# On-chip production of the bf16 selector and identity constants through a staging area, and a compensated log1p in the softplus

A Trainium2 kernel in raw Bass, reviewed for correctness before it was run.

## The reference

~~~python
import numpy as np
import jax
import jax.numpy as jnp
def _softmax(x, axis=-1):
    return jax.nn.softmax(x, axis=axis)
def _gelu(x):
    return jax.nn.gelu(x, approximate=True)
def _silu(x):
    return jax.nn.silu(x)
def _sigmoid(x):
    return jax.nn.sigmoid(x)
def _layernorm(x, axis=-1, eps=1e-05):
    m = jnp.mean(x, axis=axis, keepdims=True)
    v = jnp.var(x, axis=axis, keepdims=True)
    return (x - m) / jnp.sqrt(v + eps)
def _scatter_add(tgt, idx, src, axis=0):
    return tgt.at[idx].add(src)
def _segment_sum(src, seg, n):
    return jax.ops.segment_sum(src, seg, n)
kernel_name = 'mk_prb_d1_jaxref_r8_4991f8'
def setup_inputs(seed: int=0):
    np.random.seed(seed)
    _w = jnp.asarray
    def _L0_attn_setup():
        import jax, jax.numpy as jnp
        import numpy as np
        D = 128
        N = 64
        EPS = 1e-06
        key = jax.random.key(seed)
        ks = jax.random.split(key, 10)
        sD = 1.0 / np.sqrt(D)
        sN = 1.0 / np.sqrt(N)
        x = jax.random.normal(ks[0], (8, 512, D), dtype=jnp.float32)
        A_log = jax.random.normal(ks[1], (N,), dtype=jnp.float32)
        WB = jax.random.uniform(ks[2], (N, D), jnp.float32, -sD, sD)
        bB = jax.random.uniform(ks[3], (N,), jnp.float32, -sD, sD)
        WC = jax.random.uniform(ks[4], (N, D), jnp.float32, -sD, sD)
        bC = jax.random.uniform(ks[5], (N,), jnp.float32, -sD, sD)
        Wd = jax.random.uniform(ks[6], (1, D), jnp.float32, -sD, sD)
        bd = jax.random.uniform(ks[7], (1,), jnp.float32, -sD, sD)
        Wo = jax.random.uniform(ks[8], (D, N), jnp.float32, -sN, sN)
        bo = jax.random.uniform(ks[9], (D,), jnp.float32, -sN, sN)
        return {'x': x, 'A_log': A_log, 'WB': WB, 'bB': bB, 'WC': WC, 'bC': bC, 'Wd': Wd, 'bd': bd, 'Wo': Wo, 'bo': bo}
    _L0_attn_in = _L0_attn_setup()
    def _L0_ffn_setup():
        import jax, jax.numpy as jnp
        import numpy as np
        from jax import lax
        DIM = 128
        INTER = 64
        N_EXPERTS = 16
        TOPK = 4
        ROUTE_SCALE = 2.5
        VOCAB = 4000
        def _silu_and_mul(gu):
            gate, up = jnp.split(gu, 2, axis=-1)
            return jax.nn.silu(gate) * up
        key = jax.random.key(seed)
        ks = jax.random.split(key, 8)
        x = jax.random.normal(ks[0], (2, 64, DIM), dtype=jnp.float32)
        input_ids = jax.random.randint(ks[1], (2, 64), 0, VOCAB)
        s = 0.02
        gate_w = jax.random.normal(ks[2], (N_EXPERTS, DIM), dtype=jnp.float32) * s
        gate_b = jax.random.normal(ks[3], (N_EXPERTS,), dtype=jnp.float32) * s
        w13 = jax.random.normal(ks[4], (N_EXPERTS, 2 * INTER, DIM), dtype=jnp.float32) * s
        w2 = jax.random.normal(ks[5], (N_EXPERTS, DIM, INTER), dtype=jnp.float32) * s
        w13_s = jax.random.normal(ks[6], (2 * INTER, DIM), dtype=jnp.float32) * s
        w2_s = jax.random.normal(ks[7], (DIM, INTER), dtype=jnp.float32) * s
        return {'x': x, 'input_ids': input_ids, 'gate_w': gate_w, 'gate_b': gate_b, 'w13': w13, 'w2': w2, 'w13_s': w13_s, 'w2_s': w2_s}
    _L0_ffn_in = _L0_ffn_setup()
    _d = {'L0_attn_x': _L0_attn_in['x'], 'L0_attn_A_log': _L0_attn_in['A_log'], 'L0_attn_WB': _L0_attn_in['WB'], 'L0_attn_bB': _L0_attn_in['bB'], 'L0_attn_WC': _L0_attn_in['WC'], 'L0_attn_bC': _L0_attn_in['bC'], 'L0_attn_Wd': _L0_attn_in['Wd'], 'L0_attn_bd': _L0_attn_in['bd'], 'L0_attn_Wo': _L0_attn_in['Wo'], 'L0_attn_bo': _L0_attn_in['bo'], 'L0_ffn_input_ids': _L0_ffn_in['input_ids'], 'L0_ffn_gate_w': _L0_ffn_in['gate_w'], 'L0_ffn_gate_b': _L0_ffn_in['gate_b'], 'L0_ffn_w13': _L0_ffn_in['w13'], 'L0_ffn_w2': _L0_ffn_in['w2'], 'L0_ffn_w13_s': _L0_ffn_in['w13_s'], 'L0_ffn_w2_s': _L0_ffn_in['w2_s']}
    _x0 = _d['L0_attn_x']
    _d['L0_attn_x'] = jax.random.normal(jax.random.fold_in(jax.random.key(seed), 1), (4, 512, 128), dtype=_x0.dtype)
    del _x0
    return _d
def reference(L0_attn_x, L0_attn_A_log, L0_attn_WB, L0_attn_bB, L0_attn_WC, L0_attn_bC, L0_attn_Wd, L0_attn_bd, L0_attn_Wo, L0_attn_bo, L0_ffn_input_ids, L0_ffn_gate_w, L0_ffn_gate_b, L0_ffn_w13, L0_ffn_w2, L0_ffn_w13_s, L0_ffn_w2_s):
    def _L0_attn_ref(x, A_log, WB, bB, WC, bC, Wd, bd, Wo, bo):
        import jax, jax.numpy as jnp
        import numpy as np
        D = 128
        N = 64
        EPS = 1e-06
        A = -jax.nn.softplus(A_log)
        B_t = jnp.einsum('bld,nd->bln', x, WB) + bB
        _C_proj = jnp.einsum('bld,nd->bln', x, WC) + bC
        Delta = jax.nn.softplus(jnp.einsum('bld,nd->bln', x, Wd) + bd)
        dA = jnp.exp(A * Delta)
        dB = (dA - 1.0) / (A + EPS) * B_t
        conv = jnp.cumprod(dA, axis=1)
        ones = jnp.ones_like(dA[:, :1, :])
        Ct = jnp.concatenate([ones, conv[:, :-1, :]], axis=1)
        z = dB / (Ct + EPS)
        s = jnp.cumsum(z, axis=1)
        X_state = Ct * s
        Y = jnp.einsum('bln,dn->bld', Ct * X_state, Wo) + bo
        return Y
    def _L0_ffn_ref(x, input_ids, gate_w, gate_b, w13, w2, w13_s, w2_s):
        import jax, jax.numpy as jnp
        import numpy as np
        from jax import lax
        DIM = 128
        INTER = 64
        N_EXPERTS = 16
        TOPK = 4
        ROUTE_SCALE = 2.5
        VOCAB = 4000
        def _silu_and_mul(gu):
            gate, up = jnp.split(gu, 2, axis=-1)
            return jax.nn.silu(gate) * up
        B, S, D = x.shape
        xt = x.reshape(-1, D)
        T = xt.shape[0]
        scores = jax.nn.sigmoid(xt.astype(jnp.float32) @ gate_w.T)
        biased = scores + gate_b
        _, idx = lax.top_k(biased, TOPK)
        w = jnp.take_along_axis(scores, idx, axis=-1)
        w = w / jnp.sum(w, axis=-1, keepdims=True)
        w = w * ROUTE_SCALE
        comb = jnp.zeros((T, N_EXPERTS), jnp.float32)
        comb = comb.at[jnp.arange(T)[:, None], idx].add(w)
        comb = comb.astype(x.dtype)
        def expert_body(y, args):
            w13_e, w2_e, c_e = args
            h = _silu_and_mul(xt @ w13_e.T)
            return (y + c_e[:, None] * (h @ w2_e.T), None)
        y, _ = lax.scan(expert_body, jnp.zeros_like(xt), (w13, w2, comb.T))
        y = y + _silu_and_mul(xt @ w13_s.T) @ w2_s.T
        return y.astype(x.dtype).reshape(B, S, D)
    x = L0_attn_x
    xn = _layernorm(x, axis=-1)
    x = x + _L0_attn_ref(xn, L0_attn_A_log, L0_attn_WB, L0_attn_bB, L0_attn_WC, L0_attn_bC, L0_attn_Wd, L0_attn_bd, L0_attn_Wo, L0_attn_bo) + _L0_ffn_ref(xn, L0_ffn_input_ids, L0_ffn_gate_w, L0_ffn_gate_b, L0_ffn_w13, L0_ffn_w2, L0_ffn_w13_s, L0_ffn_w2_s)
    return x
_drawn_inputs = setup_inputs
def setup_inputs(seed=0):
    import zlib
    import numpy as np
    out = dict(_drawn_inputs(seed))
    spreads = {}
    factors = {'L0_attn_A_log': 3.142,
     'L0_attn_bB': 8.0,
     'L0_attn_Wd': 5.953,
     'L0_ffn_gate_w': 8.0,
     'L0_ffn_gate_b': 8.0,
     'L0_ffn_w13': 8.0,
     'L0_ffn_w2': 8.0,
     'L0_ffn_w13_s': 8.0,
     'L0_ffn_w2_s': 8.0,
     'L0_attn_bo': 8.0}
    for name, (base, spread) in spreads.items():
        noise = np.random.default_rng([zlib.crc32(name.encode()), seed]).standard_normal(out[name].shape)
        drawn = base * np.exp(spread * noise) if base else spread * noise
        out[name] = jnp.asarray(drawn.astype(out[name].dtype))
    for name, factor in factors.items():
        out[name] = (out[name] * factor).astype(out[name].dtype)
    return out
~~~

## The kernel before

This version passed the check below.

~~~python
from contextlib import ExitStack
import numpy as np
import concourse.bass as bass
from concourse import mybir
F32 = mybir.dt.float32
F32R = mybir.dt.float32r
BF16 = mybir.dt.bfloat16
ALU = mybir.AluOpType
ACT = mybir.ActivationFunctionType
AX_X = mybir.AxisListType.X
P = 128
BATCH, SEQ, D = 4, 512, 128
STATES = 64
EXPERTS, INTER, TOPK = 16, 64, 4
ROUTE_SCALE = 2.5
ATTN_EPS, LN_EPS = 1e-6, 1e-5
TILE = SEQ
TILES = BATCH
SUB = TILE // P
BLOCKS = TILES * SUB
PAIRS = EXPERTS // 2
STEPS = PAIRS + 1
GROUPS = BATCH // 2
ROUTE = EXPERTS + 2
PARTS = 3
ROW = EXPERTS + 1
KSEL = PARTS * ROW
TAKEN = -3.0e38
FILLER = -2.0e38
WIDE = EXPERTS + 8 - TOPK
C_ROUTE = 0
C_UP = C_ROUTE + ROUTE
C_SHARED = C_UP + PAIRS * 256
C_B = C_SHARED + 256
C_DOWN = C_B + 256
C_TAIL = C_DOWN + PAIRS * 128
C_END = C_TAIL + 256
LOADS = [(0, C_UP + 256), (C_UP + 256, C_UP + 4 * 256), (C_UP + 4 * 256, C_DOWN), (C_DOWN, C_END)]
PIECES = [(0, C_UP + 256)] + [(C_UP + 256 * e, C_UP + 256 * (e + 1)) for e in range(1, PAIRS)] + [
    (C_SHARED, C_DOWN), (C_DOWN, C_DOWN + 512), (C_DOWN + 512, C_TAIL), (C_TAIL, C_END)]
V_ALOG, V_BB, V_BO, V_BD, V_GB = 0, 1, 2, 3, 4
V_END = V_GB + EXPERTS
SELECTORS = PAIRS + 2
SILU_BUFS = 3
V_BUFS = 14
H_BUFS = 3
SPLIT_BUFS = 4
LEAD = 2
def piece_of(column):
    return next(n for n, (a, b) in enumerate(PIECES) if a <= column < b)
def load_of(piece):
    return next(n for n, (a, b) in enumerate(LOADS) if a <= PIECES[piece][0] < b)
def make_plan():
    plan = [("stats", 0), ("split", 0), ("norm", 0), ("stats", 1), ("turn", 0), ("split", 1), ("stats", 2),
            ("up", 0), ("stats", 3), ("split", 2), ("norm", 1), ("up", 1), ("split", 3), ("turn", 1), ("norm", 2),
            ("logits", 0), ("up", 2), ("split", 4), ("norm", 3), ("turn", 2), ("logits", 1), ("up", 3), ("turn", 3),
            ("split", 5), ("split", 6), ("logits", 2), ("up", 4), ("logits", 3), ("up", 5), ("split", 7),
            ("route", 0), ("up", 6), ("route", 1), ("up", 7), ("route", 2), ("split", 8), ("up", 8), ("route", 3),
            ("up", 9), ("route", 4), ("split", 9), ("up", 10), ("route", 5), ("split", 10), ("split", 11),
            ("spread", 0)]
    attention = [[("delta", 0), ("delta", 1), ("decay", 0), ("bproj", 0), ("bproj", 1), ("attn", 0)]]
    attention += [[("attn", 1), ("attn", 2), ("attn", 3)], [("attn", 4), ("attn", 5), ("attn", 6)],
                  [("attn", 7)], [("attn", 8)]]
    attention += [[("attn", 10 + n)] for n in range(9)]
    down, cast = 0, 0
    total = TILES * STEPS
    for j in range(11, total + 1):
        if j < total:
            plan.append(("up", j))
        if attention:
            plan += attention.pop(0)
        upto = min(j - LEAD, (j - 10) * total // (total - 11)) if j < total else total
        while down < upto:
            while cast < min(total, down + 1 + LEAD) and (cast < j or j == total):
                plan.append(("cast", cast))
                cast += 1
            plan.append(("down", down))
            if down % STEPS == STEPS - 1:
                plan.append(("out", down // STEPS))
            down += 1
    assert not attention
    assert plan.index(("attn", 8)) < plan.index(("cast", 8)) and plan.index(("attn", 18)) < plan.index(("cast", 26))
    order = [x for x in plan if x[0] in ("up", "cast") and x[1] % STEPS < PAIRS]
    for n, (what, k) in enumerate(order):
        if what == "up":
            ahead = sum(1 for w_, _ in order[:n] if w_ == "up") - sum(1 for w_, _ in order[:n] if w_ == "cast")
            assert ahead < V_BUFS
    return plan
def build(nc, x_rows, x_cols, weights, vectors, sel, ident, ident16, out):
    plan = make_plan()
    with ExitStack() as ctx:
        def sb(name, shape, dt=F32):
            return ctx.enter_context(nc.sbuf_tensor(name, shape, dt))
        def sem(name):
            return ctx.enter_context(nc.semaphore(name))
        xr = sb("xr", [P, BLOCKS, D])
        xt = sb("xt", [P, BATCH * SEQ])
        w = sb("w", [P, C_END])
        wh = sb("wh", [P, C_END], F32R)
        wl = sb("wl", [P, C_END], F32R)
        vec = sb("vec", [P, V_END])
        sels = sb("sels", [KSEL, SELECTORS, P], BF16)
        idf = sb("idf", [P, P])
        idb = sb("idb", [P, P], BF16)
        stats = sb("stats", [P, BLOCKS, 6])
        moments = sb("moments", [P, BLOCKS, 2])
        var_eps = sb("var_eps", [P, BLOCKS])
        neg_mean = sb("neg_mean", [P, BLOCKS])
        minus_half = sb("minus_half", [P, SUB])
        rstd = sb("rstd", [P, BLOCKS])
        xn = sb("xn", [P, BLOCKS, D])
        xh = sb("xh", [P, BATCH * SEQ], F32R)
        xl = sb("xl", [P, BATCH * SEQ], F32R)
        zb = sb("zb", [P, BLOCKS + 1])
        zabs = sb("zabs", [P, BLOCKS + 1])
        zexp = sb("zexp", [P, BLOCKS + 1])
        zln = sb("zln", [P, BLOCKS + 1])
        softplus = sb("softplus", [P, BLOCKS + 1])
        a_neg = sb("a_neg", [P, 1])
        a_eps = sb("a_eps", [P, 1])
        a_rec = sb("a_rec", [P, 1])
        bb_rec = sb("bb_rec", [P, 1])
        lexp = sb("lexp", [P, BLOCKS, EXPERTS])
        lexp1 = sb("lexp1", [P, BLOCKS, EXPERTS])
        scores = sb("scores", [P, BLOCKS, EXPERTS])
        biased = sb("biased", [P, BLOCKS, WIDE])
        top8 = sb("top8", [P, BLOCKS, 8])
        marked = sb("marked", [P, BLOCKS, WIDE])
        chosen = sb("chosen", [P, BLOCKS, EXPERTS])
        picked = sb("picked", [P, BLOCKS, EXPERTS])
        total = sb("total", [P, BLOCKS])
        total_rec = sb("total_rec", [P, BLOCKS])
        routed = sb("routed", [P, BLOCKS, ROW])
        rest1 = sb("rest1", [P, BLOCKS, ROW])
        rest2 = sb("rest2", [P, BLOCKS, ROW])
        routed16 = sb("routed16", [P, BLOCKS, PARTS, ROW], BF16)
        routed_t = sb("routed_t", [KSEL, BATCH * SEQ], BF16)
        silu = sb("silu", [P, SILU_BUFS, TILE])
        v = sb("v", [P, V_BUFS, TILE])
        h = sb("h", [P, H_BUFS, TILE])
        hh = sb("hh", [P, SPLIT_BUFS, TILE], F32R)
        hl = sb("hl", [P, SPLIT_BUFS, TILE], F32R)
        tail = sb("tail", [P, TILES, TILE])
        ones = sb("ones", [P, TILE])
        zeros = sb("zeros", [P, TILE])
        da = sb("da", [P, GROUPS, TILE])
        ct = sb("ct", [P, GROUPS, TILE + 1])
        ct_eps = sb("ct_eps", [P, GROUPS, TILE])
        ct_rec = sb("ct_rec", [P, GROUPS, TILE])
        bs = sb("bs", [P, GROUPS, TILE])
        db = sb("db", [P, GROUPS, TILE])
        z, s, state = ct_eps, da, bs
        y = sb("y", [P, 2, TILE])
        def bank(name):
            return ctx.enter_context(nc.psum_tensor(name, [P, TILE], F32))
        gate_ps = [bank("gate0"), bank("gate1")]
        up_ps = [bank("up0"), bank("up1")]
        cast_ps = bank("cast")
        y_ps = [bank("y0"), bank("y1")]
        misc_ps = bank("misc")
        turn_ps = [y_ps[0], y_ps[1], cast_ps, y_ps[0]]
        logits = misc_ps[:, 0:BLOCKS * ROUTE].rearrange("p (q r) -> p q r", r=ROUTE)
        spread_ps = [y_ps[1], misc_ps]
        pair_ps = [y_ps[1], misc_ps]
        x_in = [sem(f"x_in{b}") for b in range(TILES)]
        w_in = [sem(f"w_in{n}") for n in range(len(LOADS))]
        const_in = sem("const_in")
        xt_in = sem("xt_in")
        filled = sem("filled")
        var_done = sem("var_done")
        rstd_done = sem("rstd_done")
        norm_done = sem("norm_done")
        norm_pool = sem("norm_pool")
        turned = sem("turned")
        xh_done = sem("xh_done")
        xl_done = sem("xl_done")
        wh_done = sem("wh_done")
        wl_done = sem("wl_done")
        logits_done = sem("logits_done")
        zb_done = sem("zb_done")
        exp_done = sem("exp_done")
        act_step = sem("act_step")
        dve_step = sem("dve_step")
        pool_step = sem("pool_step")
        routed_done = sem("routed_done")
        spread_done = sem("spread_done")
        routed_t_done = sem("routed_t_done")
        delta_done = sem("delta_done")
        da_done = sem("da_done")
        b_done = sem("b_done")
        bs_done = sem("bs_done")
        ct_done = sem("ct_done")
        ct_eps_done = sem("ct_eps_done")
        db_done = sem("db_done")
        rec_done = sem("rec_done")
        z_done = sem("z_done")
        s_done = sem("s_done")
        state_done = sem("state_done")
        attn_done = sem("attn_done")
        up_done = sem("up_done")
        silu_done = sem("silu_done")
        v_done = sem("v_done")
        cast_done = sem("cast_done")
        h_done = sem("h_done")
        hh_done = sem("hh_done")
        hl_done = sem("hl_done")
        down_done = sem("down_done")
        y_done = sem("y_done")
        y_out = [sem("y_out0"), sem("y_out1")]
        block = ctx.enter_context(nc.Block())
        def pairs_before(k):
            return k // STEPS * PAIRS + min(k % STEPS, PAIRS)
        def cols(b):
            return slice(b * TILE, (b + 1) * TILE)
        def shared_half(b):
            return slice(64, 128) if b % 2 == 0 else slice(0, 64)
        def attn_half(b):
            return slice(0, 64) if b % 2 == 0 else slice(64, 128)
        @block.sync
        def _(sp):
            sp.dma_start(xr[:, 0:SUB, :], x_rows[:, 0:SUB, :]).then_inc(x_in[0], 16)
            for b in range(1, TILES):
                sp.dma_start(xr[:, b * SUB:(b + 1) * SUB, :],
                             x_rows[:, b * SUB:(b + 1) * SUB, :]).then_inc(x_in[b], 16)
                if b == 1:
                    sp.dma_start(vec[:], vectors).then_inc(const_in, 16)
                    sp.dma_start(sels[:], sel).then_inc(const_in, 16)
                    sp.dma_start(idb[:], ident16).then_inc(const_in, 16)
            sp.dma_start(xt[:], x_cols).then_inc(xt_in, 16)
            for b in range(TILES):
                sp.wait_ge(y_done, b + 1)
                sp.dma_start(out[:, cols(b)], y[:, b % 2, :]).then_inc(y_out[b % 2], 16)
            for n in range(2):
                sp.wait_ge(y_out[n], 16 * TILES // 2)
        @block.gpsimd
        def _(pool):
            steps = [0]
            def link(ins):
                steps[0] += 1
                ins.then_inc(pool_step, 1)
                pool.wait_ge(pool_step, steps[0])
            pool.memset(minus_half[:], -0.5).then_inc(filled, 1)
            pool.memset(ones[:], 1.0).then_inc(filled, 1)
            pool.memset(zeros[:], 0.0).then_inc(filled, 1)
            pool.memset(ct[:, :, 0:1], 1.0).then_inc(filled, 1)
            pool.memset(biased[:, :, EXPERTS:WIDE], FILLER).then_inc(filled, 1)
            pool.wait_ge(filled, 5)
            for what, n in plan:
                if what == "stats":
                    q = slice(n * SUB, (n + 1) * SUB)
                    pool.wait_ge(var_done, n + 1)
                    pool.tensor_tensor(rstd[:, q], var_eps[:, q], minus_half[:], ALU.pow).then_inc(rstd_done, 1)
                if what == "norm" and n > 0:
                    pool.wait_ge(rstd_done, n + 1)
                    for q in range(n * SUB, (n + 1) * SUB):
                        last = pool.tensor_scalar(xn[:, q, :], xr[:, q, :], neg_mean[:, q:q + 1],
                                                  rstd[:, q:q + 1], ALU.add, ALU.mult)
                    last.then_inc(norm_pool, 1)
                if what == "split":
                    a, b = PIECES[n]
                    pool.wait_ge(wh_done, n + 1)
                    pool.tensor_tensor(wl[:, a:b], w[:, a:b], wh[:, a:b].bitcast(F32),
                                       ALU.subtract).then_inc(wl_done, 1)
                if what == "attn" and n % 10 == 1:
                    g = n // 10
                    pool.wait_ge(ct_done, g + 1)
                    pool.tensor_scalar(ct_eps[:, g, :], ct[:, g, 0:TILE], ATTN_EPS, 1.0, ALU.add,
                                       ALU.mult).then_inc(ct_eps_done, 1)
                if what == "attn" and n % 10 == 6:
                    g = n // 10
                    pool.wait_ge(rec_done, 4 * (g + 1))
                    pool.wait_ge(db_done, g + 1)
                    pool.tensor_tensor(z[:, g, :], db[:, g, :], ct_rec[:, g, :], ALU.mult).then_inc(z_done, 1)
                if what == "attn" and n % 10 == 7:
                    g = n // 10
                    pool.wait_ge(s_done, g + 1)
                    pool.tensor_tensor(state[:, g, :], ct[:, g, 0:TILE], s[:, g, :],
                                       ALU.mult).then_inc(state_done, 1)
                if what == "cast":
                    b, e = divmod(n, STEPS)
                    pool.wait_ge(hh_done, n + 1)
                    if n >= SPLIT_BUFS:
                        pool.wait_ge(down_done, n - SPLIT_BUFS + 1)
                    src = h[:, pairs_before(n) % H_BUFS, :] if e < PAIRS else tail[:, b, :]
                    pool.tensor_tensor(hl[:, n % SPLIT_BUFS, :], src, hh[:, n % SPLIT_BUFS, :].bitcast(F32),
                                       ALU.subtract).then_inc(hl_done, 1)
        @block.scalar
        def _(act):
            steps = [0]
            def link(ins):
                steps[0] += 1
                ins.then_inc(act_step, 1)
                act.wait_ge(act_step, steps[0])
            for n, (a, b) in enumerate(LOADS):
                act.dma_start(w[:, a:b], weights[:, a:b]).then_inc(w_in[n], 16)
                if n == 0:
                    act.dma_start(idf[:], ident).then_inc(const_in, 16)
            act.preload_act_table_set("silu_and_others")
            for what, n in plan:
                if what == "split":
                    a, b = PIECES[n]
                    act.wait_ge(w_in[load_of(n)], 16)
                    act.activation(wh[:, a:b], w[:, a:b], ACT.Copy).then_inc(wh_done, 1)
                if what == "turn":
                    act.wait_ge(turned, n + 1)
                    act.activation(xh[:, cols(n)], turn_ps[n][:], ACT.Copy).then_inc(xh_done, 1)
                if what == "route" and n == 0:
                    act.preload_act_table_set("natural_log_exp_and_others")
                    act.wait_ge(zb_done, 1)
                    act.activation(lexp[:], logits[:, :, 0:EXPERTS], ACT.Exp, scale=-1.0).then_inc(exp_done, 1)
                    link(act.activation(zabs[:], zb[:], ACT.Abs))
                    link(act.activation(zexp[:], zabs[:], ACT.Exp, scale=-1.0))
                    act.activation(zln[:], zexp[:], ACT.Ln, bias=1.0).then_inc(exp_done, 1)
                    act.preload_act_table_set("silu_and_others")
                if what == "spread":
                    for m in range(2):
                        act.wait_ge(spread_done, m + 1)
                        act.activation(routed_t[:, 2 * m * TILE:(2 * m + 2) * TILE],
                                       spread_ps[m][:].bitcast(BF16)[0:KSEL, :], ACT.Copy).then_inc(routed_t_done, 1)
                if what == "decay":
                    act.preload_act_table_set("natural_log_exp_and_others")
                    act.wait_ge(routed_done, 2)
                    for g in range(GROUPS):
                        act.wait_ge(delta_done, g + 1)
                        act.activation(da[:, g, :], pair_ps[g][:], ACT.Exp, scale=a_neg[:, 0:1]).then_inc(da_done, 1)
                    act.preload_act_table_set("silu_and_others")
                if what == "bproj":
                    act.wait_ge(b_done, n + 1)
                    act.activation(bs[:, n, :], pair_ps[n][:], ACT.Identity, bias=bb_rec[:, 0:1],
                                   scale=a_rec[:, 0:1]).then_inc(bs_done, 1)
                if what == "up":
                    b, e = divmod(n, STEPS)
                    act.wait_ge(up_done, n + 1)
                    if n >= SILU_BUFS:
                        act.wait_ge(v_done, n - SILU_BUFS + 1)
                    if e < PAIRS:
                        act.activation(silu[:, n % SILU_BUFS, :], gate_ps[n % 2][:], ACT.Silu).then_inc(silu_done, 1)
                    else:
                        act.activation(silu[shared_half(b), n % SILU_BUFS, :], gate_ps[n % 2][attn_half(b), :],
                                       ACT.Silu).then_inc(silu_done, 1)
                if what == "cast":
                    b, e = divmod(n, STEPS)
                    if e < PAIRS:
                        act.wait_ge(h_done, pairs_before(n) + 1)
                    else:
                        act.wait_ge(v_done, n + 1)
                        act.wait_ge(attn_done, b + 1)
                    if n >= SPLIT_BUFS:
                        act.wait_ge(down_done, n - SPLIT_BUFS + 1)
                    src = h[:, pairs_before(n) % H_BUFS, :] if e < PAIRS else tail[:, b, :]
                    act.activation(hh[:, n % SPLIT_BUFS, :], src, ACT.Copy).then_inc(hh_done, 1)
        @block.vector
        def _(dve):
            steps = [0]
            def link(ins):
                steps[0] += 1
                ins.then_inc(dve_step, 1)
                dve.wait_ge(dve_step, steps[0])
            for what, n in plan:
                if what == "stats":
                    dve.wait_ge(x_in[n], 16)
                    qs = range(n * SUB, (n + 1) * SUB)
                    for q in qs:
                        last = dve.bn_stats(stats[:, q, :], xr[:, q, :])
                    link(last)
                    for q in qs:
                        last = dve.bn_aggr(moments[:, q, :], stats[:, q, :])
                    link(last)
                    dve.tensor_scalar(neg_mean[:, qs.start:qs.stop], moments[:, qs.start:qs.stop, 0], -1.0, None,
                                      ALU.mult)
                    dve.tensor_scalar(var_eps[:, qs.start:qs.stop], moments[:, qs.start:qs.stop, 1], LN_EPS, None,
                                      ALU.add).then_inc(var_done, 1)
                if what == "norm" and n == 0:
                    dve.wait_ge(rstd_done, 1)
                    dve.wait_ge(var_done, 1)
                    for q in range(SUB):
                        last = dve.tensor_scalar(xn[:, q, :], xr[:, q, :], neg_mean[:, q:q + 1],
                                                 rstd[:, q:q + 1], ALU.add, ALU.mult)
                    last.then_inc(norm_done, 1)
                if what == "turn":
                    dve.wait_ge(xh_done, n + 1)
                    dve.tensor_tensor(xl[:, cols(n)], turn_ps[n][:], xh[:, cols(n)].bitcast(F32),
                                      ALU.subtract).then_inc(xl_done, 1)
                if what == "route" and n == 0:
                    dve.wait_ge(const_in, 64)
                    dve.wait_ge(logits_done, TILES)
                    dve.wait_ge(filled, 5)
                    dve.tensor_copy(zb[:, BLOCKS:BLOCKS + 1], vec[:, V_ALOG:V_ALOG + 1])
                    dve.tensor_scalar(zb[:, 0:BLOCKS], logits[:, :, EXPERTS], vec[:, V_BD:V_BD + 1], None,
                                      ALU.add).then_inc(zb_done, 1)
                if what == "route" and n == 1:
                    dve.wait_ge(exp_done, 1)
                    link(dve.tensor_scalar(lexp1[:], lexp[:], 1.0, None, ALU.add))
                    link(dve.reciprocal(scores[:], lexp1[:]))
                    link(dve.tensor_tensor(biased[:, :, 0:EXPERTS], scores[:],
                                           vec[:, None, V_GB:V_END].to_broadcast([P, BLOCKS, EXPERTS]), ALU.add))
                if what == "route" and n == 2:
                    for q in range(BLOCKS):
                        last = dve.max(top8[:, q, :], biased[:, q, 0:EXPERTS])
                    link(last)
                    link(dve.memset(top8[:, :, TOPK:8], FILLER))
                if what == "route" and n == 3:
                    for q in range(BLOCKS):
                        last = dve.match_replace(marked[:, q, :], top8[:, q, :], biased[:, q, :], TAKEN)
                    link(last)
                    link(dve.tensor_tensor(chosen[:], marked[:, :, 0:EXPERTS], biased[:, :, 0:EXPERTS],
                                           ALU.not_equal))
                if what == "route" and n == 4:
                    link(dve.tensor_tensor(picked[:], scores[:], chosen[:], ALU.mult))
                    link(dve.tensor_reduce(total[:], picked[:], AX_X, ALU.add))
                    link(dve.reciprocal(total_rec[:], total[:]))
                    link(dve.scalar_tensor_tensor(out=routed[:, :, 0:EXPERTS], in0=picked[:], scalar=ROUTE_SCALE,
                                                  in1=total_rec[:, :, None].to_broadcast([P, BLOCKS, EXPERTS]),
                                                  op0=ALU.mult, op1=ALU.mult))
                    dve.wait_ge(exp_done, 2)
                    link(dve.scalar_tensor_tensor(out=softplus[:], in0=zb[:], scalar=0.0, in1=zln[:], op0=ALU.max,
                                                  op1=ALU.add))
                    link(dve.tensor_copy(routed[:, :, EXPERTS], softplus[:, 0:BLOCKS]))
                if what == "route" and n == 5:
                    link(dve.tensor_copy(routed16[:, :, 0, :], routed[:]))
                    link(dve.tensor_tensor(rest1[:], routed[:], routed16[:, :, 0, :], ALU.subtract))
                    link(dve.tensor_copy(routed16[:, :, 1, :], rest1[:]))
                    link(dve.tensor_tensor(rest2[:], rest1[:], routed16[:, :, 1, :], ALU.subtract))
                    dve.tensor_copy(routed16[:, :, 2, :], rest2[:]).then_inc(routed_done, 1)
                    link(dve.tensor_scalar(a_neg[:], softplus[:, BLOCKS:BLOCKS + 1], -1.0, None, ALU.mult))
                    link(dve.tensor_scalar(a_eps[:], a_neg[:], ATTN_EPS, None, ALU.add))
                    link(dve.reciprocal(a_rec[:], a_eps[:]))
                    dve.tensor_tensor(bb_rec[:], vec[:, V_BB:V_BB + 1], a_rec[:], ALU.mult).then_inc(routed_done, 1)
                if what == "attn":
                    g, part = divmod(n, 10)
                    if part == 0:
                        dve.wait_ge(da_done, g + 1)
                        dve.tensor_tensor_scan(ct[:, g, 1:TILE + 1], da[:, g, :], zeros[:], 1.0, ALU.mult,
                                               ALU.add).then_inc(ct_done, 1)
                    if part == 1:
                        dve.wait_ge(bs_done, g + 1)
                        dve.scalar_tensor_tensor(out=db[:, g, :], in0=da[:, g, :], scalar=1.0, in1=bs[:, g, :],
                                                 op0=ALU.subtract, op1=ALU.mult).then_inc(db_done, 1)
                    if 2 <= part < 6:
                        c = slice((part - 2) * P, (part - 1) * P)
                        dve.wait_ge(ct_eps_done, g + 1)
                        dve.reciprocal(ct_rec[:, g, c], ct_eps[:, g, c]).then_inc(rec_done, 1)
                    if part == 7:
                        dve.wait_ge(z_done, g + 1)
                        dve.tensor_tensor_scan(s[:, g, :], ones[:], z[:, g, :], 0.0, ALU.mult,
                                               ALU.add).then_inc(s_done, 1)
                    if part == 8:
                        dve.wait_ge(state_done, g + 1)
                        for b in (2 * g, 2 * g + 1):
                            half = attn_half(b)
                            dve.tensor_tensor(tail[half, b, :], ct[half, g, 0:TILE], state[half, g, :],
                                              ALU.mult).then_inc(attn_done, 1)
                if what == "up":
                    b, e = divmod(n, STEPS)
                    dve.wait_ge(silu_done, n + 1)
                    if e < PAIRS:
                        dve.tensor_tensor(v[:, pairs_before(n) % V_BUFS, :], silu[:, n % SILU_BUFS, :],
                                          up_ps[n % 2][:], ALU.mult).then_inc(v_done, 1)
                    else:
                        half = shared_half(b)
                        dve.tensor_tensor(tail[half, b, :], silu[half, n % SILU_BUFS, :], gate_ps[n % 2][half, :],
                                          ALU.mult).then_inc(v_done, 1)
                if what == "cast" and n % STEPS < PAIRS:
                    i = pairs_before(n)
                    dve.wait_ge(cast_done, i + 1)
                    dve.wait_ge(v_done, n + 1)
                    if i >= H_BUFS:
                        k = next(k for k in range(n) if pairs_before(k) == i - H_BUFS and k % STEPS < PAIRS)
                        dve.wait_ge(hl_done, k + 1)
                    dve.tensor_tensor(h[:, i % H_BUFS, :], v[:, i % V_BUFS, :], cast_ps[:],
                                      ALU.mult).then_inc(h_done, 1)
                if what == "out":
                    dve.wait_ge(down_done, STEPS * (n + 1))
                    dve.wait_ge(xt_in, 16)
                    if n >= 2:
                        dve.wait_ge(y_out[n % 2], 16 * (n // 2))
                    dve.scalar_tensor_tensor(out=y[:, n % 2, :], in0=y_ps[n % 2][:], scalar=vec[:, V_BO:V_BO + 1],
                                             in1=xt[:, cols(n)], op0=ALU.add, op1=ALU.add).then_inc(y_done, 1)
        @block.tensor
        def _(pe):
            def product(dst, column, width, moving, first=True, last=True, lo_moving=None):
                h_, l_ = wh[:, column:column + width], wl[:, column:column + width]
                pe.matmul(dst, h_, moving, start=first, stop=False)
                pe.matmul(dst, l_, moving, start=False, stop=False)
                return pe.matmul(dst, h_, lo_moving, start=False, stop=last)
            for what, n in plan:
                if what == "turn":
                    if n == 0:
                        pe.wait_ge(const_in, 64)
                        pe.wait_ge(norm_done, 1)
                    else:
                        pe.wait_ge(norm_pool, n)
                    if n == 3:
                        pe.wait_ge(xl_done, 1)
                    for q in range(SUB):
                        last = pe.transpose(turn_ps[n][:, q * P:(q + 1) * P], xn[:, n * SUB + q, :], idf[:])
                    last.then_inc(turned, 1)
                if what == "logits":
                    pe.wait_ge(xl_done, n + 1)
                    pe.wait_ge(wl_done, 1)
                    r = slice(C_ROUTE, C_ROUTE + ROUTE)
                    for q in range(n * SUB, (n + 1) * SUB):
                        t = slice(q * P, (q + 1) * P)
                        pe.matmul(logits[:, q, :], xh[:, t], wh[:, r], start=True, stop=False)
                        pe.matmul(logits[:, q, :], xl[:, t], wh[:, r], start=False, stop=False)
                        last = pe.matmul(logits[:, q, :], xh[:, t], wl[:, r], start=False, stop=True)
                    last.then_inc(logits_done, 1)
                if what == "spread":
                    pe.wait_ge(routed_done, 1)
                    pe.wait_ge(xl_done, 2)
                    for m in range(2):
                        for q in range(BLOCKS // 2):
                            last = pe.transpose(spread_ps[m][:].bitcast(BF16)[0:KSEL, q * P:(q + 1) * P],
                                                routed16[:, m * BLOCKS // 2 + q, :, :].rearrange("p a r -> p (a r)"),
                                                idb[:])
                        last.then_inc(spread_done, 1)
                if what == "delta":
                    pe.wait_ge(routed_t_done, 2)
                    pe.matmul(pair_ps[n][:], sels[:, PAIRS, :], routed_t[:, cols(2 * n)], start=True, stop=False)
                    pe.matmul(pair_ps[n][:], sels[:, PAIRS + 1, :], routed_t[:, cols(2 * n + 1)], start=False,
                              stop=True).then_inc(delta_done, 1)
                if what == "bproj":
                    pe.wait_ge(da_done, n + 1)
                    pe.wait_ge(wl_done, piece_of(C_B) + 1)
                    for m in range(2):
                        c = cols(2 * n + m)
                        last = product(pair_ps[n][:], C_B + m * P, P, xh[:, c], first=m == 0, last=m == 1,
                                       lo_moving=xl[:, c])
                    last.then_inc(b_done, 1)
                if what == "up":
                    b, e = divmod(n, STEPS)
                    c = cols(b)
                    pe.wait_ge(xl_done, b + 1)
                    if n >= 2:
                        pe.wait_ge(v_done, n - 1)
                    if e < PAIRS:
                        pe.wait_ge(wl_done, piece_of(C_UP + 256 * e) + 1)
                        product(gate_ps[n % 2][:], C_UP + 256 * e, P, xh[:, c], lo_moving=xl[:, c])
                        last = product(up_ps[n % 2][:], C_UP + 256 * e + P, P, xh[:, c], lo_moving=xl[:, c])
                    else:
                        pe.wait_ge(wl_done, piece_of(C_SHARED) + 1)
                        last = product(gate_ps[n % 2][:], C_SHARED + (b % 2) * P, P, xh[:, c], lo_moving=xl[:, c])
                    last.then_inc(up_done, 1)
                if what == "cast" and n % STEPS < PAIRS:
                    b, e = divmod(n, STEPS)
                    i = pairs_before(n)
                    pe.wait_ge(routed_t_done, 2)
                    pe.wait_ge(xl_done, 3)
                    if i:
                        pe.wait_ge(h_done, i)
                    pe.matmul(cast_ps[:], sels[:, e, :], routed_t[:, cols(b)], start=True,
                              stop=True).then_inc(cast_done, 1)
                if what == "down":
                    b, e = divmod(n, STEPS)
                    pe.wait_ge(hl_done, n + 1)
                    if e == 0:
                        pe.wait_ge(wl_done, len(PIECES))
                        if b == 0:
                            pe.wait_ge(xl_done, 4)
                        if b == 1:
                            pe.wait_ge(bs_done, 1)
                        if b >= 2:
                            pe.wait_ge(y_done, b - 1)
                    column = C_DOWN + P * e if e < PAIRS else C_TAIL + P * (b % 2)
                    product(y_ps[b % 2][:], column, P, hh[:, n % SPLIT_BUFS, :], first=e == 0, last=e == PAIRS,
                            lo_moving=hl[:, n % SPLIT_BUFS, :]).then_inc(down_done, 1)
def layouts(a):
    zero = np.zeros((P, STATES), np.float32)
    x = a["L0_attn_x"].reshape(BATCH * SEQ, D)
    w13, w2 = a["L0_ffn_w13"], a["L0_ffn_w2"]
    gate_up = w13.reshape(PAIRS, 2, 2, INTER, D).transpose(4, 0, 2, 1, 3).reshape(D, PAIRS * 256)
    down = w2.reshape(PAIRS, 2, D, INTER).transpose(1, 3, 0, 2).reshape(P, PAIRS * D)
    gate_s, up_s = a["L0_ffn_w13_s"][:INTER].T, a["L0_ffn_w13_s"][INTER:].T
    wb, wo, w2_s, wd = a["L0_attn_WB"].T, a["L0_attn_Wo"].T, a["L0_ffn_w2_s"].T, a["L0_attn_Wd"].T
    weights = np.concatenate([
        a["L0_ffn_gate_w"].T, wd, wd, gate_up, gate_s, up_s, up_s, gate_s, wb, zero, zero, wb, down,
        np.concatenate([wo, w2_s]), np.concatenate([w2_s, wo])], axis=1)
    vectors = np.concatenate([
        np.tile(a["L0_attn_A_log"], 2)[:, None], np.tile(a["L0_attn_bB"], 2)[:, None], a["L0_attn_bo"][:, None],
        np.tile(a["L0_attn_bd"], P)[:, None], np.tile(a["L0_ffn_gate_b"][None, :], (P, 1))], axis=1)
    import ml_dtypes
    sel = np.zeros((KSEL, SELECTORS, P), np.float32)
    for part in range(PARTS):
        for e in range(EXPERTS):
            sel[part * ROW + e, e // 2, (e % 2) * INTER:(e % 2 + 1) * INTER] = 1
        sel[part * ROW + EXPERTS, PAIRS, 0:STATES] = 1
        sel[part * ROW + EXPERTS, PAIRS + 1, STATES:P] = 1
    return {
        "x_rows": x.reshape(BLOCKS, P, D).transpose(1, 0, 2),
        "x_cols": x.T,
        "weights": weights,
        "vectors": vectors,
        "sel": sel.astype(ml_dtypes.bfloat16),
        "ident": np.eye(P, dtype=np.float32),
        "ident16": np.eye(P, dtype=np.float32).astype(ml_dtypes.bfloat16),
    }
def kernel(**inputs):
    import concourse.bacc as bacc
    from concourse.bass_utils import run_bass_kernel_spmd
    arrays = {k: np.ascontiguousarray(v) for k, v in layouts({k: np.asarray(v) for k, v in inputs.items()}).items()}
    nc = bacc.Bacc("TRN2", target_bir_lowering=False, num_devices=1)
    args = [nc.dram_tensor(k, v.shape, mybir.dt.from_np(v.dtype), kind="ExternalInput").ap()
            for k, v in arrays.items()]
    out = nc.dram_tensor("out", (D, BATCH * SEQ), F32, kind="ExternalOutput").ap()
    build(nc, *args, out)
    result = run_bass_kernel_spmd(nc, [arrays], core_ids=[0]).results[0]["out"]
    return np.ascontiguousarray(result.T).reshape(BATCH, SEQ, D)
~~~

## The change

The kernel stops taking bf16 constants from DRAM. The selector matrix now arrives in float32, is staged in the `tail` buffer before that buffer has its real use, and ScalarE casts it into `sels`; `idb` is cast from the float32 identity already on chip. A new plan step `("consts", 0)` and a semaphore `consts_done` order these casts. The softplus also gains a correction that restores the bits lost when 1 + exp(-|z|) is rounded before the logarithm.

~~~diff
--- before.py
+++ after.py
@@ -53,9 +53,9 @@
 def make_plan():
     plan = [("stats", 0), ("split", 0), ("norm", 0), ("stats", 1), ("turn", 0), ("split", 1), ("stats", 2),
             ("up", 0), ("stats", 3), ("split", 2), ("norm", 1), ("up", 1), ("split", 3), ("turn", 1), ("norm", 2),
             ("logits", 0), ("up", 2), ("split", 4), ("norm", 3), ("turn", 2), ("logits", 1), ("up", 3), ("turn", 3),
-            ("split", 5), ("split", 6), ("logits", 2), ("up", 4), ("logits", 3), ("up", 5), ("split", 7),
+            ("split", 5), ("split", 6), ("logits", 2), ("up", 4), ("logits", 3), ("up", 5), ("split", 7), ("consts", 0),
             ("route", 0), ("up", 6), ("route", 1), ("up", 7), ("route", 2), ("split", 8), ("up", 8), ("route", 3),
             ("up", 9), ("route", 4), ("split", 9), ("up", 10), ("route", 5), ("split", 10), ("split", 11),
             ("spread", 0)]
     attention = [[("delta", 0), ("delta", 1), ("decay", 0), ("bproj", 0), ("bproj", 1), ("attn", 0)]]
@@ -85,9 +85,9 @@
         if what == "up":
             ahead = sum(1 for w_, _ in order[:n] if w_ == "up") - sum(1 for w_, _ in order[:n] if w_ == "cast")
             assert ahead < V_BUFS
     return plan
-def build(nc, x_rows, x_cols, weights, vectors, sel, ident, ident16, out):
+def build(nc, x_rows, x_cols, weights, vectors, sel, ident, out):
     plan = make_plan()
     with ExitStack() as ctx:
         def sb(name, shape, dt=F32):
             return ctx.enter_context(nc.sbuf_tensor(name, shape, dt))
@@ -113,9 +113,14 @@
         xl = sb("xl", [P, BATCH * SEQ], F32R)
         zb = sb("zb", [P, BLOCKS + 1])
         zabs = sb("zabs", [P, BLOCKS + 1])
         zexp = sb("zexp", [P, BLOCKS + 1])
+        zexp1 = sb("zexp1", [P, BLOCKS + 1])
+        zexp1_rec = sb("zexp1_rec", [P, BLOCKS + 1])
+        zlost = sb("zlost", [P, BLOCKS + 1])
+        zfix = sb("zfix", [P, BLOCKS + 1])
         zln = sb("zln", [P, BLOCKS + 1])
+        zlog1p = sb("zlog1p", [P, BLOCKS + 1])
         softplus = sb("softplus", [P, BLOCKS + 1])
         a_neg = sb("a_neg", [P, 1])
         a_eps = sb("a_eps", [P, 1])
         a_rec = sb("a_rec", [P, 1])
@@ -140,8 +145,10 @@
         h = sb("h", [P, H_BUFS, TILE])
         hh = sb("hh", [P, SPLIT_BUFS, TILE], F32R)
         hl = sb("hl", [P, SPLIT_BUFS, TILE], F32R)
         tail = sb("tail", [P, TILES, TILE])
+        sels_in = tail[0:KSEL, 0:3, :].rearrange("k t n -> k (t n)")[:, 0:SELECTORS * P].rearrange(
+            "k (s n) -> k s n", s=SELECTORS)
         ones = sb("ones", [P, TILE])
         zeros = sb("zeros", [P, TILE])
         da = sb("da", [P, GROUPS, TILE])
         ct = sb("ct", [P, GROUPS, TILE + 1])
@@ -161,8 +168,9 @@
         turn_ps = [y_ps[0], y_ps[1], cast_ps, y_ps[0]]
         logits = misc_ps[:, 0:BLOCKS * ROUTE].rearrange("p (q r) -> p q r", r=ROUTE)
         spread_ps = [y_ps[1], misc_ps]
         pair_ps = [y_ps[1], misc_ps]
+        consts_done = sem("consts_done")
         x_in = [sem(f"x_in{b}") for b in range(TILES)]
         w_in = [sem(f"w_in{n}") for n in range(len(LOADS))]
         const_in = sem("const_in")
         xt_in = sem("xt_in")
@@ -223,10 +231,9 @@
                 sp.dma_start(xr[:, b * SUB:(b + 1) * SUB, :],
                              x_rows[:, b * SUB:(b + 1) * SUB, :]).then_inc(x_in[b], 16)
                 if b == 1:
                     sp.dma_start(vec[:], vectors).then_inc(const_in, 16)
-                    sp.dma_start(sels[:], sel).then_inc(const_in, 16)
-                    sp.dma_start(idb[:], ident16).then_inc(const_in, 16)
+                    sp.dma_start(sels_in, sel).then_inc(const_in, 16)
             sp.dma_start(xt[:], x_cols).then_inc(xt_in, 16)
             for b in range(TILES):
                 sp.wait_ge(y_done, b + 1)
                 sp.dma_start(out[:, cols(b)], y[:, b % 2, :]).then_inc(y_out[b % 2], 16)
@@ -300,8 +307,12 @@
                 if what == "split":
                     a, b = PIECES[n]
                     act.wait_ge(w_in[load_of(n)], 16)
                     act.activation(wh[:, a:b], w[:, a:b], ACT.Copy).then_inc(wh_done, 1)
+                if what == "consts":
+                    act.wait_ge(const_in, 48)
+                    act.activation(sels[:], sels_in, ACT.Copy).then_inc(consts_done, 1)
+                    act.activation(idb[:], idf[:], ACT.Copy).then_inc(consts_done, 1)
                 if what == "turn":
                     act.wait_ge(turned, n + 1)
                     act.activation(xh[:, cols(n)], turn_ps[n][:], ACT.Copy).then_inc(xh_done, 1)
                 if what == "route" and n == 0:
@@ -381,9 +392,9 @@
                     dve.wait_ge(xh_done, n + 1)
                     dve.tensor_tensor(xl[:, cols(n)], turn_ps[n][:], xh[:, cols(n)].bitcast(F32),
                                       ALU.subtract).then_inc(xl_done, 1)
                 if what == "route" and n == 0:
-                    dve.wait_ge(const_in, 64)
+                    dve.wait_ge(const_in, 48)
                     dve.wait_ge(logits_done, TILES)
                     dve.wait_ge(filled, 5)
                     dve.tensor_copy(zb[:, BLOCKS:BLOCKS + 1], vec[:, V_ALOG:V_ALOG + 1])
                     dve.tensor_scalar(zb[:, 0:BLOCKS], logits[:, :, EXPERTS], vec[:, V_BD:V_BD + 1], None,
@@ -412,9 +423,15 @@
                     link(dve.scalar_tensor_tensor(out=routed[:, :, 0:EXPERTS], in0=picked[:], scalar=ROUTE_SCALE,
                                                   in1=total_rec[:, :, None].to_broadcast([P, BLOCKS, EXPERTS]),
                                                   op0=ALU.mult, op1=ALU.mult))
                     dve.wait_ge(exp_done, 2)
-                    link(dve.scalar_tensor_tensor(out=softplus[:], in0=zb[:], scalar=0.0, in1=zln[:], op0=ALU.max,
+                    link(dve.tensor_scalar(zexp1[:], zexp[:], 1.0, None, ALU.add))
+                    link(dve.scalar_tensor_tensor(out=zlost[:], in0=zexp1[:], scalar=1.0, in1=zexp[:],
+                                                  op0=ALU.subtract, op1=ALU.subtract))
+                    link(dve.reciprocal(zexp1_rec[:], zexp1[:]))
+                    link(dve.tensor_tensor(zfix[:], zlost[:], zexp1_rec[:], ALU.mult))
+                    link(dve.tensor_tensor(zlog1p[:], zln[:], zfix[:], ALU.subtract))
+                    link(dve.scalar_tensor_tensor(out=softplus[:], in0=zb[:], scalar=0.0, in1=zlog1p[:], op0=ALU.max,
                                                   op1=ALU.add))
                     link(dve.tensor_copy(routed[:, :, EXPERTS], softplus[:, 0:BLOCKS]))
                 if what == "route" and n == 5:
                     link(dve.tensor_copy(routed16[:, :, 0, :], routed[:]))
@@ -447,8 +464,9 @@
                     if part == 8:
                         dve.wait_ge(state_done, g + 1)
                         for b in (2 * g, 2 * g + 1):
                             half = attn_half(b)
+                            dve.wait_ge(consts_done, 1)
                             dve.tensor_tensor(tail[half, b, :], ct[half, g, 0:TILE], state[half, g, :],
                                               ALU.mult).then_inc(attn_done, 1)
                 if what == "up":
                     b, e = divmod(n, STEPS)
@@ -457,8 +475,9 @@
                         dve.tensor_tensor(v[:, pairs_before(n) % V_BUFS, :], silu[:, n % SILU_BUFS, :],
                                           up_ps[n % 2][:], ALU.mult).then_inc(v_done, 1)
                     else:
                         half = shared_half(b)
+                        dve.wait_ge(consts_done, 1)
                         dve.tensor_tensor(tail[half, b, :], silu[half, n % SILU_BUFS, :], gate_ps[n % 2][half, :],
                                           ALU.mult).then_inc(v_done, 1)
                 if what == "cast" and n % STEPS < PAIRS:
                     i = pairs_before(n)
@@ -485,9 +504,9 @@
                 return pe.matmul(dst, h_, lo_moving, start=False, stop=last)
             for what, n in plan:
                 if what == "turn":
                     if n == 0:
-                        pe.wait_ge(const_in, 64)
+                        pe.wait_ge(const_in, 48)
                         pe.wait_ge(norm_done, 1)
                     else:
                         pe.wait_ge(norm_pool, n)
                     if n == 3:
@@ -505,8 +524,9 @@
                         pe.matmul(logits[:, q, :], xl[:, t], wh[:, r], start=False, stop=False)
                         last = pe.matmul(logits[:, q, :], xh[:, t], wl[:, r], start=False, stop=True)
                     last.then_inc(logits_done, 1)
                 if what == "spread":
+                    pe.wait_ge(consts_done, 2)
                     pe.wait_ge(routed_done, 1)
                     pe.wait_ge(xl_done, 2)
                     for m in range(2):
                         for q in range(BLOCKS // 2):
@@ -577,9 +597,8 @@
         np.concatenate([wo, w2_s]), np.concatenate([w2_s, wo])], axis=1)
     vectors = np.concatenate([
         np.tile(a["L0_attn_A_log"], 2)[:, None], np.tile(a["L0_attn_bB"], 2)[:, None], a["L0_attn_bo"][:, None],
         np.tile(a["L0_attn_bd"], P)[:, None], np.tile(a["L0_ffn_gate_b"][None, :], (P, 1))], axis=1)
-    import ml_dtypes
     sel = np.zeros((KSEL, SELECTORS, P), np.float32)
     for part in range(PARTS):
         for e in range(EXPERTS):
             sel[part * ROW + e, e // 2, (e % 2) * INTER:(e % 2 + 1) * INTER] = 1
@@ -589,11 +608,10 @@
         "x_rows": x.reshape(BLOCKS, P, D).transpose(1, 0, 2),
         "x_cols": x.T,
         "weights": weights,
         "vectors": vectors,
-        "sel": sel.astype(ml_dtypes.bfloat16),
+        "sel": sel,
         "ident": np.eye(P, dtype=np.float32),
-        "ident16": np.eye(P, dtype=np.float32).astype(ml_dtypes.bfloat16),
     }
 def kernel(**inputs):
     import concourse.bacc as bacc
     from concourse.bass_utils import run_bass_kernel_spmd
~~~

## The check

The check is the build for the chip, then a run in the instruction-level simulator with its race detector on. The run must end, and the outputs must be finite and agree with the reference within bounds. The ways it can end:

A. it passes
B. a data race: two accesses to the same memory (SBUF, PSUM or DRAM) that nothing orders, a PSUM bank conflict among them
C. a semaphore race: a wait that different increments can meet, or an increment or clear that is not ordered with a wait and can change what the wait sees
D. deadlock or hang: instructions wait on each other for ever, whether the build finds the cycle, the simulator stops, or the run times out
E. NaN or inf turns up in an output or on the way
F. wrong values: finite, but they differ from the reference by more than the check allows
G. a read of memory that was never written or still holds another tile's data, or an access out of bounds
H. the build refuses the kernel: no space, an operand or instruction that the hardware rules do not allow, or a check of the builder such as low-precision accumulation
I. the chip stops the program with an error

## The review, before the run

**Staging in `tail` (riskiest place).** `sels_in` covers partitions 0 to 50 and the first 10 × 128 = 1280 of 3 × 512 = 1536 floats. The SP DMA writes all of it, so the cast reads no unwritten bytes. The reader is `act.activation(sels[:], sels_in, ACT.Copy)`, behind `act.wait_ge(const_in, 48)`.

The later writers of `tail` are both on VectorE: the shared-expert product in "up" and the product in attention part 8. Each now stands behind `dve.wait_ge(consts_done, 1)`. That covers the write after the cast's read and, through ACT's wait, the write after the DMA. The first such writer is `("up", 8)`, which uses partitions 64:128 and does not even overlap; the first overlapping one comes later behind the same wait. Readers of `tail` in "cast" wait on `v_done` and `attn_done`, and both halves of each batch are rewritten by then.

**`const_in` count.** Three DMAs remain: `vec`, `sels_in` and `idf`, so 48 is the full sum. All waits, in ACT consts, DVE route 0 and PE turn 0, use 48. No wait asks for a partial sum across the two queues, and no 64 is left over.

**`consts_done`.** It has two increments, both from ACT in program order: 1 after `sels`, 2 after `idb`. DVE needs only the first, because only that one reads `tail`. PE waits for 2 in "spread", ahead of the `idb` transposes. The selector matmuls in "delta" and "cast" follow "spread" in PE's order, so that one wait covers them.

**Deadlock.** ACT reaches "consts" after `("split", 7)` and waits there only for DMAs issued at the start without any wait. It comes before ACT's route 0, and DVE's first wait on it comes at `("up", 8)`. No cycle forms. The other engines ignore the new plan entry, and the assertions in `make_plan` compare only other entries.

**Softplus reads.** DVE reads `zexp` after `dve.wait_ge(exp_done, 2)`. The second increment is on the `zln` activation, and ACT passed `link` on `zexp` before it, so `zexp` has landed. Each new DVE step is wrapped in `link`, which closes the same-engine read-after-write hazard.

**Numerics.** With w = fl(1+u), `zlost` = (w−1)−u, and ln(w) − zlost/w is the right first-order log1p. For u below half an ulp, w = 1, ln is 0 and the result is u. The Trainium skill, "ScalarE: Activation LUTs", says scale and bias form one rounded multiply-add, so the logarithm's argument equals `zexp1`. Even if a simulator kept more digits, the extra error is at most about 6e-8 absolute, the order the earlier version tolerated. The reciprocal input lies in [1, 2], so no inf arises. Zeros and ones are exact in bf16.

**Shapes and dtypes.** `sel` is (51, 10, 128) float32 into a float32 view of that shape, so the SP DMA casts nothing. The Trainium skill, "DMA: Bandwidth & Descriptors", ties casting DMAs to GpSimd, and none is needed here. The merge of `t` and `n` is contiguous, and the partition comes only from the first dimension. The dict order in `layouts` matches the new `build` signature, and no use of `ml_dtypes` or `ident16` remains.

**Space.** The earlier tensors sum to 207,364 bytes per partition. Five new 68-byte tensors make 207,704, against about 212,992 usable by the Trainium skill, "SBUF — State Buffer". Padding of a few dozen bytes per tensor still fits.

**PSUM.** No bank assignment changed. `misc_ps` is rewritten in "spread" only after `routed_done`, which follows `exp_done` and the DVE reads. `y_ps` and `cast_ps` keep their `xl_done` and `bs_done` waits.

Least trust goes to the reuse of `tail` as a staging buffer, but both kinds of writer carry the wait.

A 0.91, B 0.03, C 0.01, D 0.01, E 0.005, F 0.015, G 0.005, H 0.01, I 0.005.

Forecast: A.

## The result

The version passed the check.

## Which parts matter

Each of these was run through the same check:

- the change without its part at lines 385 to 451 (from `dve.wait_ge(const_in, 64)`) of the kernel before: deadlocked ("DeadlockException: Deadlock detected! / simulate(): machine quiescent with 19 timeline(s) still parked — deadlock: /   core 0 I-1070: parked on SemWait { wait: SyncWait { sync_type: semaphore, id: 144, ant_name: Some("v_done"), wait_mode: sem_ge_imm, wait_value: Some(7), wait_reg: None }, receive_overhead_ns: 12 }")
- the change without its part at lines 461 to 489 (from `dve.tensor_tensor(tail[half, b, :], silu[half, n % SILU_BUFS, :], gate`) of the kernel before: deadlocked ("DeadlockException: Deadlock detected! / simulate(): machine quiescent with 39 timeline(s) still parked — deadlock: /   core 0 I-100: parked on DeviceAcquire { device: Engine { engine: Pool, component: WAIT_STAGE }, role: OTHER, parts: DeviceParts { mask: 65535, mode: 0 } }")

## Why

**The change alters the `const_in` count, and all its waits had to follow.** Of the old four DMAs one went, that of the bf16 identity, and the selector's now lands in `sels_in`. What remains is `vec`, `sels_in` and `idf`, so the sum is 3 × 16 = 48. ScalarE in "consts", VectorE in route 0 and TensorE in turn 0 all wait for 48, the full sum. One value left at 64 can never be met.

The two runs with a part left out show this.

- Lines 385 to 451 contain VectorE's `dve.wait_ge(const_in, 64)`. Restored, it parks VectorE in route 0. Only `("up", 0)` to `("up", 5)` come earlier in the plan, so `v_done` stays at 6. TensorE, further on at `("up", 8)`, asks for `n - 1` = 7, which matches the `v_done` wait value 7 in the message. VectorE, earlier in the plan, holds the increment that TensorE needs.
- Lines 461 to 489 contain TensorE's `pe.wait_ge(const_in, 64)` in turn 0. Restored, `turned` never rises. ScalarE parks in turn 0, before its `("split", 1)`, so `wh_done` stays at 1 while GpSimd's `("split", 1)` asks for 2. The message names an instruction that cannot enter the Pool engine's wait stage. That fits this chain, though the message does not name the wait ahead of it.

**`tail` as staging.** The selector occupies partitions 0 to 50 and 1280 floats, which is tiles 0 and 1 and 256 columns of tile 2. The writers that overlap it are attention part 8 for batches 0 and 2 (partitions 0:64) and the shared-expert product of batch 1. The first in the plan is `("attn", 8)`. All stand behind `dve.wait_ge(consts_done, 1)`, which the `sels` cast raises. That cast waited for the DMA, so DMA write, cast read and later overwrite form one chain of semaphores.

Putting the increment only on `idb` would leave TensorE's wait for 2 unmet. Another slip would be to skip one of the two VectorE sites. Even then another path exists: `silu_done`, and the chain to `state_done`, come from ScalarE instructions after "consts", and TensorE's own wait for 2 in "spread" precedes `delta_done`, on which `da_done` depends. Whether the race detector would accept a kernel that relies on these was not run.

**Readers of the casts.** TensorE waits `pe.wait_ge(consts_done, 2)` in "spread". "delta" and every "cast" come later in TensorE's stream, so `sels` and `idb` are both complete. The values 0 and 1 are exact in bf16.

**Softplus.** `zexp` is complete before `exp_done` reaches 2, because ScalarE links it before `Ln`. Each new VectorE step is wrapped in `link`. With w = fl(1+u), the code forms ln(w) − ((w−1)−u)/w. Its divisor lies in [1, 2], and it yields u when w rounds to 1. A flipped sign in `zfix` would double the rounding loss instead of removing it.

**Not settled.** Each left-out part mixed a `const_in` count with a `consts_done` wait, and the first also held the softplus change. Both stopped on the count, so neither tests the waits on `tail` or the correction. The version before passed without the correction, so its benefit is not shown. The pass shows only that these parts do no harm to the check.

## On a chip

The pass leaves open how accurate `Ln` is on a chip. The correction removes only the rounding of 1 + u, and the Trainium skill, "ScalarE: Activation LUTs", says table results are not exact in fp32 and lists no measured error for `ln`. It does say scale and bias act as one multiply-add with a single rounding, on which the correction relies; no chip run is shown.

## The review in hindsight

The forecast was right. The deciding steps were the count "so 48 is the full sum. All waits, in ACT consts, DVE route 0 and PE turn 0, use 48" and the check that both kinds of `tail` writer carry the wait. The runs confirm the first: with one consumer left at 64, the kernel deadlocks. The space count of 207,364 bytes plus 340 also adds up.

The ranking of risk is not confirmed. The review put `tail` first, yet both shown failures fit the `const_in` count. It also did not note that the `consts_done` waits on VectorE are backed by a second path: `silu_done`, and the chain behind `state_done`, come from ScalarE instructions later than "consts". That path bears on what a missing wait there would cost, which was not run.

## What to carry to other kernels

When a change removes a DMA from a shared completion semaphore, recount the increments and check every engine that waits on it: one threshold left at the old sum deadlocked this kernel in each of two runs. The instruction named in a deadlock may belong to an engine far from the wrong wait, so walk back in plan order to the wait that no increment can meet. When several edits are left out together, the first failure can hide the rest, so such a run may say nothing about the others.
